# Tail of the attention pipeline: gate scheduling over the last four steps, and a last step split in two halves for mixing, projection, residual and store

A Trainium2 kernel in raw Bass, reviewed for correctness before it was run.

## The reference

~~~python
import numpy as np
import jax
import jax.numpy as jnp
def _softmax(x, axis=-1):
    return jax.nn.softmax(x, axis=axis)
def _gelu(x):
    return jax.nn.gelu(x, approximate=True)
def _silu(x):
    return jax.nn.silu(x)
def _sigmoid(x):
    return jax.nn.sigmoid(x)
def _layernorm(x, axis=-1, eps=1e-05):
    m = jnp.mean(x, axis=axis, keepdims=True)
    v = jnp.var(x, axis=axis, keepdims=True)
    return (x - m) / jnp.sqrt(v + eps)
def _scatter_add(tgt, idx, src, axis=0):
    return tgt.at[idx].add(src)
def _segment_sum(src, seg, n):
    return jax.ops.segment_sum(src, seg, n)
kernel_name = 'mk_conv_preact_d1_conv_nchw128_r2_94fca1'
def setup_inputs(seed: int=0):
    np.random.seed(seed)
    _w = jnp.asarray
    def _rec_inputs():
        import jax
        import jax.numpy as jnp
        _gk = jax.random.key(seed)
        x = -0.000125 + 0.9999 * jax.random.normal(jax.random.fold_in(_gk, 1), (4, 64, 128, 128), jnp.float32)
        return x
    x = _rec_inputs()
    def _L0_conv_setup():
        import jax, jax.numpy as jnp
        import numpy as np
        import math
        B, DIM, H, W = (4, 64, 128, 128)
        HEADS, WS = (4, 8)
        C = DIM // HEADS
        HW = WS * WS
        def _forward(x, w_qkv, b_qkv, w_dw, b_dw, temperature, w_mlp, b_mlp, w_proj, b_proj):
            b, _, h, w = x.shape
            qkv = jnp.einsum('bchw,oc->bohw', x, w_qkv) + b_qkv[None, :, None, None]
            qkv = jax.lax.conv_general_dilated(qkv, w_dw, window_strides=(1, 1), padding=((1, 1), (1, 1)), feature_group_count=3 * DIM, dimension_numbers=('NCHW', 'OIHW', 'NCHW')) + b_dw[None, :, None, None]
            pad_h = (WS - h % WS) % WS
            pad_w = (WS - w % WS) % WS
            qkv = jnp.pad(qkv, ((0, 0), (0, 0), (0, pad_h), (0, pad_w)))
            Hx, Wx = (h + pad_h, w + pad_w)
            h1, w1 = (Hx // WS, Wx // WS)
            qkv = qkv.reshape(b, 3, HEADS, C, h1, WS, w1, WS)
            qkv = qkv.transpose(1, 0, 4, 6, 2, 3, 5, 7).reshape(3, b * h1 * w1, HEADS, C, HW)
            q, k, v = (qkv[0], qkv[1], qkv[2])
            attn = jnp.einsum('nhcx,nhdx->nhcd', q, k) * temperature[None]
            attn = jax.nn.softmax(attn, axis=-1)
            out = jnp.einsum('nhcd,nhdx->nhcx', attn, v)
            gate = jax.nn.gelu(jnp.einsum('nhcx,yx->nhcy', v, w_mlp) + b_mlp, approximate=False)
            out = out * gate
            out = out.reshape(b, h1, w1, HEADS, C, WS, WS)
            out = out.transpose(0, 3, 4, 1, 5, 2, 6).reshape(b, DIM, Hx, Wx)
            out = out[:, :, :h, :w]
            out = jnp.einsum('bchw,oc->bohw', out, w_proj) + b_proj[None, :, None, None]
            return out
        key = jax.random.key(seed)
        ks = jax.random.split(key, 9)
        s = 0.05
        return {'x': jax.random.normal(ks[0], (B, DIM, H, W), jnp.float32), 'w_qkv': jax.random.normal(ks[1], (3 * DIM, DIM), jnp.float32) * s, 'b_qkv': jax.random.normal(ks[2], (3 * DIM,), jnp.float32) * s, 'w_dw': jax.random.normal(ks[3], (3 * DIM, 1, 3, 3), jnp.float32) * s, 'b_dw': jax.random.normal(ks[4], (3 * DIM,), jnp.float32) * s, 'temperature': jnp.ones((HEADS, 1, 1), jnp.float32) / math.sqrt(DIM), 'w_mlp': jax.random.normal(ks[5], (HW, HW), jnp.float32) * s, 'b_mlp': jax.random.normal(ks[6], (HW,), jnp.float32) * s, 'w_proj': jax.random.normal(ks[7], (DIM, DIM), jnp.float32) * s, 'b_proj': jax.random.normal(ks[8], (DIM,), jnp.float32) * s}
    _L0_conv_all = _L0_conv_setup()
    _L0_conv_in = {k: v for k, v in _L0_conv_all.items() if k in ('w_qkv', 'b_qkv', 'w_dw', 'b_dw', 'temperature', 'w_mlp', 'b_mlp', 'w_proj', 'b_proj')}
    del _L0_conv_all
    return {'x': x, 'L0_conv_w_qkv': _L0_conv_in['w_qkv'], 'L0_conv_b_qkv': _L0_conv_in['b_qkv'], 'L0_conv_w_dw': _L0_conv_in['w_dw'], 'L0_conv_b_dw': _L0_conv_in['b_dw'], 'L0_conv_temperature': _L0_conv_in['temperature'], 'L0_conv_w_mlp': _L0_conv_in['w_mlp'], 'L0_conv_b_mlp': _L0_conv_in['b_mlp'], 'L0_conv_w_proj': _L0_conv_in['w_proj'], 'L0_conv_b_proj': _L0_conv_in['b_proj']}
def reference(x, L0_conv_w_qkv, L0_conv_b_qkv, L0_conv_w_dw, L0_conv_b_dw, L0_conv_temperature, L0_conv_w_mlp, L0_conv_b_mlp, L0_conv_w_proj, L0_conv_b_proj):
    import jax
    import jax.numpy as jnp
    def _L0_conv_ref(x, w_qkv, b_qkv, w_dw, b_dw, temperature, w_mlp, b_mlp, w_proj, b_proj):
        import jax, jax.numpy as jnp
        import numpy as np
        import math
        B, DIM, H, W = (4, 64, 128, 128)
        HEADS, WS = (4, 8)
        C = DIM // HEADS
        HW = WS * WS
        def _forward(x, w_qkv, b_qkv, w_dw, b_dw, temperature, w_mlp, b_mlp, w_proj, b_proj):
            b, _, h, w = x.shape
            qkv = jnp.einsum('bchw,oc->bohw', x, w_qkv) + b_qkv[None, :, None, None]
            qkv = jax.lax.conv_general_dilated(qkv, w_dw, window_strides=(1, 1), padding=((1, 1), (1, 1)), feature_group_count=3 * DIM, dimension_numbers=('NCHW', 'OIHW', 'NCHW')) + b_dw[None, :, None, None]
            pad_h = (WS - h % WS) % WS
            pad_w = (WS - w % WS) % WS
            qkv = jnp.pad(qkv, ((0, 0), (0, 0), (0, pad_h), (0, pad_w)))
            Hx, Wx = (h + pad_h, w + pad_w)
            h1, w1 = (Hx // WS, Wx // WS)
            qkv = qkv.reshape(b, 3, HEADS, C, h1, WS, w1, WS)
            qkv = qkv.transpose(1, 0, 4, 6, 2, 3, 5, 7).reshape(3, b * h1 * w1, HEADS, C, HW)
            q, k, v = (qkv[0], qkv[1], qkv[2])
            attn = jnp.einsum('nhcx,nhdx->nhcd', q, k) * temperature[None]
            attn = jax.nn.softmax(attn, axis=-1)
            out = jnp.einsum('nhcd,nhdx->nhcx', attn, v)
            gate = jax.nn.gelu(jnp.einsum('nhcx,yx->nhcy', v, w_mlp) + b_mlp, approximate=False)
            out = out * gate
            out = out.reshape(b, h1, w1, HEADS, C, WS, WS)
            out = out.transpose(0, 3, 4, 1, 5, 2, 6).reshape(b, DIM, Hx, Wx)
            out = out[:, :, :h, :w]
            out = jnp.einsum('bchw,oc->bohw', out, w_proj) + b_proj[None, :, None, None]
            return out
        return _forward(x, w_qkv, b_qkv, w_dw, b_dw, temperature, w_mlp, b_mlp, w_proj, b_proj)
    def _gn(v, G=32, eps=1e-05):
        B_, C_, H_, W_ = v.shape
        g = v.reshape(B_, G, C_ // G, H_, W_)
        m = jnp.mean(g, axis=(2, 3, 4), keepdims=True)
        s = jnp.var(g, axis=(2, 3, 4), keepdims=True)
        return ((g - m) / jnp.sqrt(s + eps)).reshape(v.shape)
    def _ln_c(v, eps=1e-06):
        m = jnp.mean(v, axis=1, keepdims=True)
        s = jnp.var(v, axis=1, keepdims=True)
        return (v - m) / jnp.sqrt(s + eps)
    def _ln_t(v, eps=1e-05):
        m = jnp.mean(v, axis=-1, keepdims=True)
        s = jnp.var(v, axis=-1, keepdims=True)
        return (v - m) / jnp.sqrt(s + eps)
    def _to_tokens(v):
        B_, C_, H_, W_ = v.shape
        return v.reshape(B_, C_, H_ * W_).transpose(0, 2, 1)
    def _from_tokens(t, like):
        B_, C_, H_, W_ = like.shape
        return t.transpose(0, 2, 1).reshape(B_, C_, H_, W_)
    x = x + _L0_conv_ref(_gn(x), L0_conv_w_qkv, L0_conv_b_qkv, L0_conv_w_dw, L0_conv_b_dw, L0_conv_temperature, L0_conv_w_mlp, L0_conv_b_mlp, L0_conv_w_proj, L0_conv_b_proj)
    return x
_drawn_inputs = setup_inputs
def setup_inputs(seed=0):
    import zlib
    import numpy as np
    out = dict(_drawn_inputs(seed))
    spreads = {'L0_conv_temperature': (0.125, 0.6)}
    factors = {'L0_conv_w_qkv': 8.0,
     'L0_conv_b_qkv': 8.0,
     'L0_conv_w_dw': 8.0,
     'L0_conv_b_dw': 8.0,
     'L0_conv_w_mlp': 8.0,
     'L0_conv_b_mlp': 8.0,
     'L0_conv_w_proj': 8.0,
     'L0_conv_b_proj': 64.0}
    for name, (base, spread) in spreads.items():
        noise = np.random.default_rng([zlib.crc32(name.encode()), seed]).standard_normal(out[name].shape)
        drawn = base * np.exp(spread * noise) if base else spread * noise
        out[name] = jnp.asarray(drawn.astype(out[name].dtype))
    for name, factor in factors.items():
        out[name] = (out[name] * factor).astype(out[name].dtype)
    return out
~~~

## The kernel before

This version passed the check below.

Parts that the change does not touch are left out, as marked.

~~~python
from contextlib import ExitStack
import numpy as np
import concourse.bass as bass
from concourse import mybir
ALU = mybir.AluOpType
ACT = mybir.ActivationFunctionType
F32 = mybir.dt.float32
AX_X = mybir.AxisListType.X
B, C, H, W = 4, 64, 128, 128
HEADS, WS = 4, 8
HW = WS * WS
QKV = 3 * C
P = 2 * C
PAIRS = B // 2
TAPS = 9
EPS = 1e-5
BAND = 2 * WS
BANDS = H // BAND
CHUNKS = PAIRS * BANDS
COLS = W // WS
HALF = C // 2
NW = 4 * COLS
BATCH = 4
BATCHES = COLS // BATCH
STEPS = CHUNKS * BATCHES
TAIL = STEPS - BATCHES
PATCH = WS + 2
NPATCH = PATCH * PATCH
EDGES = 9
K = NPATCH + EDGES
FIXED = NPATCH + 3
TOP = FIXED + 3
PIECE = 12
PIECES = QKV // PIECE
WIDE = 2 * BATCH
STAT_ROWS = 512 // W
STATS = H // STAT_ROWS
SPLIT = 16
GATES = 3
LOOKS = (2, 2, 1, 1)
NEG = -3.0e38
TAP_ROWS = 32
PX = 2
TILES = P // TAP_ROWS
BUILDS = HW // (PX * TILES)
def band_of(n):
    return n if n < BANDS else CHUNKS - 1 - n
def rows_used(n):
    return TOP if band_of(n) == 0 else K if band_of(n) == BANDS - 1 else FIXED
def units():
    order = [("mean", 0), ("var", 0)]
    order += [("dw", 0, v) for v in range(3 * HALF // SPLIT)]
    for i in range(STEPS):
        order += fillers(i)
    return {name: at for at, name in enumerate(order)}
def fillers(i):
    n, a = i // BATCHES + 1, i % BATCHES
    if n == CHUNKS:
        return []
    if a < 2:
        fill = [("mix", n, g) for g in range(8 * a, 8 * a + 8)]
    else:
        fill = [("dw", n, v) for v in range(3 * (a - 2), 3 * (a - 2) + 3)]
    if (n, a) == (BANDS - 1, 0):
        fill += [("mean", 1)]
    if (n, a) == (BANDS - 1, 1):
        fill += [("var", 1)]
    return fill
def gates_in(i):
    return (0, 1) if i == 0 else (i + 1, i + 2) if i % 2 and i + 2 < STEPS else ()
def gelus_in(i):
    a = i % BATCHES
    return (0, 1) if i == 0 else (i, i + 1) if a == 2 else gates_in(i) if a == 3 else ()
def looks_until(i):
    return min(i // BATCHES * sum(LOOKS) + sum(LOOKS[:i % BATCHES]), STATS)
def build(nc, x, taps, hot, edges, weights, out):
    with ExitStack() as ctx:
        def sb(name, shape, dt=F32):
            return ctx.enter_context(nc.sbuf_tensor(name, shape, dt))
        def psum(name, shape):
            return ctx.enter_context(nc.psum_tensor(name, shape, F32))
        def sem(name):
            return ctx.enter_context(nc.semaphore(name))
        z = sb("z", [P, QKV, NW])
        dw = sb("dw", [P, QKV, HW])
        qkv = sb("qkv", [P, 2, 3, NW, HALF])
        staged = sb("staged", [P, 2, BAND, W])
        T = sb("T", [P, BAND + 2, W + 2])
        patches = sb("patches", [P, 2, COLS, NPATCH])
        seen = sb("seen", [P, 2, STAT_ROWS, W])
        scores = sb("scores", [P, WIDE, C])
        probs_t = sb("probs_t", [P, WIDE, C])
        v_t = sb("v_t", [P, BATCH * P])
        gate = sb("gate", [P, GATES, 2, BATCH, HW])
        neg_max = sb("neg_max", [P, WIDE])
        total = sb("total", [P, WIDE])
# ... lines 97 to 101 left out
        zeros = sb("zeros", [P, 2 * (BAND + 2)])
        norm = sb("norm", [P, PAIRS, 2])
        sizes = (P, P, HW, 2 * P, QKV, C, HW, 1)
        consts = sb("consts", [P, sum(sizes)])
        at = [sum(sizes[:n]) for n in range(len(sizes) + 1)]
# ... lines 107 to 129 left out
        staged_in = [sem("staged_in0"), sem("staged_in1")]
        stored = [sem("stored0"), sem("stored1")]
        zeroed = sem("zeroed")
        taps_ready = sem("taps_ready")
# ... lines 134 to 145 left out
        seen_done = sem("seen_done")
        patches_ready = sem("patches_ready")
        gate_done = sem("gate_done")
        scores_done = sem("scores_done")
        v_t_done = sem("v_t_done")
        mix_done = sem("mix_done")
        proj_done = sem("proj_done")
        masked = sem("masked")
        max_ready = sem("max_ready")
        shifted = sem("shifted")
        exp_ready = sem("exp_ready")
        total_ready = sem("total_ready")
        inv_ready = sem("inv_ready")
        probs_ready = sem("probs_ready")
        probs_t_ready = sem("probs_t_ready")
        v_t_ready = sem("v_t_ready")
        gate_biased = sem("gate_biased")
        gate_ready = sem("gate_ready")
        table_loaded = sem("table_loaded")
        mixed_ready = sem("mixed_ready")
        out_ready = sem("out_ready")
        narrow_scores = scores[:].rearrange("p w d -> p (w d)")[:, 0:WIDE * HALF].rearrange("p (w d) -> p w d", d=HALF)
        narrow_probs_t = probs_t[:].rearrange("p w d -> p (w d)")[:, 0:WIDE * HALF].rearrange("p (w d) -> p w d", d=HALF)
        def scores_of(i):
            return narrow_scores if i >= TAIL else scores[:]
        def probs_of(i):
            return narrow_probs_t if i >= TAIL else probs_t[:]
        number = units()
        halves = x.rearrange("(j b) c h w -> j (b c) h w", j=PAIRS)
        bands = out.rearrange("(j b) c h w -> j (b c) h w", j=PAIRS)
        def wait_full(engine, unit):
            engine.wait_ge(full[number[unit] % 2], number[unit] // 2 + 1)
        def wait_free(engine, unit):
            engine.wait_ge(free[number[unit] % 2], number[unit] // 2 + 1)
        def buffer(unit):
            return number[unit] % 2
        def band_rows(n):
            top = band_of(n) * BAND - 1
            return max(top, 0), min(top + BAND + 2, H), max(-top, 0)
        def evacuate_first(engine, copy, g):
            engine.wait_ge(first_full[g % 4], g // 4 + 1)
            copy(z[0:NPATCH, :, 4 * g:4 * g + 4].rearrange("p c (b t) -> p c b t", t=2),
                 quarter[g % 4][0:NPATCH, :, 0:2 * QKV].rearrange("p t (b c) -> p c b t", b=2)
                 ).then_inc(first_free[g % 4], 1)
        def evacuate_mix(engine, copy, n, g):
            unit = ("mix", n, g)
            wait_full(engine, unit)
            copy(z[0:NPATCH, :, 4 * g:4 * g + 4].rearrange("p c (b t) -> p c b t", t=2),
                 work[buffer(unit)][0:NPATCH, :, 0:2 * QKV].rearrange("p t (b c) -> p c b t", b=2)
                 ).then_inc(free[buffer(unit)], 1)
        def evacuate_dw(engine, copy, n, v):
            unit = ("dw", n, v)
            if n > 1:
                engine.wait_ge(v_t_done, (n - 1) * BATCHES)
            wait_full(engine, unit)
            kind, at = kind_of(v)
# ... lines 202 to 208 left out
        def _(sp):
            def load_t(n):
                sp.wait_ge(patches_ready, n)
                lo, hi, to = band_rows(n)
                sp.dma_start(T[:, to:to + hi - lo, 1:1 + W], halves[n // BANDS, :, lo:hi, :]).then_inc(t_in, 16)
            def prefill(n):
                if n < 2:
                    sp.wait_ge(seen_done, 2 * BANDS)
                else:
                    sp.wait_ge(stored[n % 2], (n // 2) * 16)
                rows = slice(band_of(n) * BAND, (band_of(n) + 1) * BAND)
                sp.dma_start(staged[:, n % 2], halves[n // BANDS, :, rows, :]).then_inc(staged_in[n % 2], 16)
            def load_seen(i):
                for p in range(looks_until(i), looks_until(i + 1)):
                    if p >= 2:
                        sp.wait_ge(seen_done, 2 * BANDS + p - 1)
                    rows = slice(p * STAT_ROWS, (p + 1) * STAT_ROWS)
                    sp.dma_start(seen[:, p % 2], halves[1, :, rows, :]).then_inc(seen_in[p % 2], 16)
            def top_rows(which, p):
                wait_full(sp, ("dw", which * BANDS, 5))
                piece = slice(p * PIECE * NW, (p + 1) * PIECE * NW)
                sp.dma_start(z[FIXED:TOP].rearrange("p c w -> p (c w)")[:, piece],
                             edges[EDGES + 3 * which:EDGES + 3 * which + 3, piece]).then_inc(edges_in, 16)
            def store(n):
                sp.wait_ge(out_ready, (n + 1) * BATCHES)
                rows = slice(band_of(n) * BAND, (band_of(n) + 1) * BAND)
                sp.dma_start(bands[n // BANDS, :, rows, :], staged[:, n % 2]).then_inc(stored[n % 2], 16)
            for n in range(BANDS - 1):
                sp.dma_start(first[n], halves[0, :, n * BAND:(n + 1) * BAND, :]).then_inc(x_in[n], 16)
            sp.dma_start(first[-1][:, 0:BAND // 2], halves[0, :, H - BAND:H - BAND // 2, :]).then_inc(x_in[-1], 16)
            sp.dma_start(first[-1][:, BAND // 2:], halves[0, :, H - BAND // 2:, :]).then_inc(x_last, 16)
            sp.wait_ge(x_last, 16)
            sp.dma_start(z[NPATCH:K].rearrange("p c w -> p (c w)"), edges[0:EDGES]).then_inc(edges_in, 16)
            prefill(0)
            prefill(1)
            load_t(1)
            load_seen(0)
            for n in range(CHUNKS):
                if n + 2 < CHUNKS:
                    load_t(n + 2)
                if n:
                    store(n - 1)
                load_seen(BATCHES * n + 1)
                if n and n + 1 < CHUNKS:
                    prefill(n + 1)
                load_seen(BATCHES * n + 2)
                load_seen(BATCHES * n + 3)
                load_seen(BATCHES * n + 4)
                if 0 < n % BANDS < 5:
                    for p in range(4):
                        top_rows(n // BANDS, 4 * (n % BANDS - 1) + p)
            last = CHUNKS - 1
            for a in range(BATCHES):
                sp.wait_ge(out_ready, last * BATCHES + a + 1)
                columns = slice(a * BATCH * WS, (a + 1) * BATCH * WS)
                sp.dma_start(bands[PAIRS - 1, :, 0:BAND, columns],
                             staged[:, last % 2, :, columns]).then_inc(stored[last % 2], 16)
            sp.wait_ge(stored[0], 16 * (CHUNKS // 2))
            sp.wait_ge(stored[1], 16 * (CHUNKS // 2 - 1 + BATCHES))
        @block.gpsimd
        def _(pool):
            nc.gpsimd.memset(zeros[:], 0.0).then_inc(zeroed, 1)
        @block.scalar
        def _(act):
            act.dma_start(tap_w[:], taps).then_inc(taps_in, 16)
            act.dma_start(hot_b, hot).then_inc(hot_in, 16)
            act.dma_start(consts[:], weights).then_inc(consts_in, 16)
            def copy(to, of):
                return nc.scalar.activation(to, of, ACT.Copy)
            def evacuate_build(m):
                act.wait_ge(built, m + 1)
                px = PX * TILES
                copy(dw[0:K, :, m * px:(m + 1) * px].rearrange("p c (r x) -> p c r x", x=PX),
                     banks[m % 2][0:K, :, 0:PX * QKV].rearrange("p r (x c) -> p c r x", x=PX)).then_inc(dw_ready, 1)
            def deviation(pair):
                wait_free(act, ("var", pair))
                nc.scalar.activation(small[:, 3:4], small[:, 2:3], ACT.Sqrt).then_inc(deviated, 1)
            def exponent(i):
                act.wait_ge(shifted, i + 1)
                nc.scalar.activation(scores_of(i), scores_of(i), ACT.Exp).then_inc(exp_ready, 1)
            def v_up(i):
                act.wait_ge(v_t_done, i + 1)
                if i:
                    act.wait_ge(mix_done, i)
                nc.scalar.activation(v_t[:], turn_ps, ACT.Copy).then_inc(v_t_ready, 1)
            def gelu(j):
                act.wait_ge(gate_biased, j + 1)
                nc.scalar.activation(gate[:, j % GATES], gate[:, j % GATES], ACT.Gelu).then_inc(gate_ready, 1)
            def exp_table(k):
                if k:
# ... lines 299 to 361 left out
        def _(dve):
            links = [0]
            def copy(to, of):
                return nc.vector.tensor_copy(to, of)
            def link(ins):
# ... lines 367 to 369 left out
            def aggregate(pair):
                dve.wait_ge(seen_done, 2 * BANDS + pair * STATS)
                nc.vector.bn_aggr(mean_var[:], stats[:].rearrange("p n k -> p (n k)")).then_inc(aggregated, 1)
            def centre(pair):
                unit = ("mean", pair)
                wait_full(dve, unit)
                mean = norm[:, pair, 0:1]
                nc.vector.tensor_copy(mean, work[buffer(unit)][:, 0, 0:1]).then_inc(free[buffer(unit)], 1)
                wait_free(dve, unit)
                link(nc.vector.tensor_tensor(small[:, 0:1], mean_var[:, 0:1], mean, ALU.subtract))
                nc.vector.scalar_tensor_tensor(small[:, 1:2], small[:, 0:1], small[:, 0:1], mean_var[:, 1:2],
                                               op0=ALU.mult, op1=ALU.add).then_inc(centred, 1)
            def variance(pair):
                unit = ("var", pair)
                wait_full(dve, unit)
                nc.vector.tensor_scalar(small[:, 2:3], work[buffer(unit)][:, 0, 0:1], EPS, None,
                                        ALU.add).then_inc(free[buffer(unit)], 1)
            def normaliser(pair):
                dve.wait_ge(deviated, pair + 1)
# ... lines 389 to 393 left out
            def pad(edge, pair):
                size = edge.shape[1] * edge.shape[2]
                over = zeros[:, 0:size] if size <= 2 * (BAND + 2) else zeros[:, 0:1].to_broadcast([P, size])
                over = over.rearrange("p (r c) -> p r c", r=edge.shape[1])
                link(nc.vector.tensor_scalar(edge, over, norm[:, pair, 0:1], None, ALU.add))
            def pads(n):
                pair, band = n // BANDS, band_of(n)
                if n:
                    dve.wait_ge(t_in, n * 16)
                else:
                    dve.wait_ge(zeroed, 1)
                    dve.wait_ge(first_copied, 1)
# ... lines 406 to 412 left out
                if n == 1:
                    dve.wait_ge(first_full[3], COLS // 4)
                if n > 1:
                    wait_full(dve, ("mix", n - 1, COLS - 1))
            def normalise(n, b, at=0, size=COLS):
                pair = n // BANDS
                rows = T[:, b * WS:b * WS + PATCH, at * WS:]
                line = rows.ap[1][0]
                windows = bass.AP(rows.tensor, rows.offset, [rows.ap[0], [WS, size], [line, PATCH], [1, PATCH]])
                last = nc.vector.tensor_scalar(patches[:, b, at:at + size].rearrange("p w (r c) -> p w r c", r=PATCH),
                                               windows, norm[:, pair, 0:1], norm[:, pair, 1:2], ALU.subtract, ALU.mult)
                if b == 1:
                    last.then_inc(patches_ready if at + size == COLS else half_ready, 1)
            def look(p):
                dve.wait_ge(seen_in[p % 2], (p // 2 + 1) * 16)
                nc.vector.bn_stats(stats[:, p], seen[:, p % 2]).then_inc(seen_done, 1)
            def mix(i):
                dve.wait_ge(mix_done, i + 1)
                dve.wait_ge(gate_ready, i + 1)
                held = gate[:, i % GATES].rearrange("p b g y -> p b (g y)")
                nc.vector.tensor_tensor(held, pair_ps[:, :, 0:BATCH * HW], held, ALU.mult).then_inc(mixed_ready, 1)
            def scores_up(i):
                dve.wait_ge(scores_done, i + 1)
                if i:
                    dve.wait_ge(probs_t_ready, i)
                here = scores_of(i)
                size, mask = (HALF, head_mask[:]) if i >= TAIL else (C, other_head)
                over = [P, 2, BATCH, size]
                nc.vector.tensor_tensor(here.rearrange("p (h g) d -> p h g d", h=2),
                                        score_ps[:, :, 0:BATCH * size].rearrange("p h (g d) -> p h g d", d=size),
                                        mask.unsqueeze(1).unsqueeze(1).to_broadcast(over),
                                        ALU.add).then_inc(masked, 1)
                dve.wait_ge(masked, i + 1)
                nc.vector.tensor_reduce(neg_max[:], here, AX_X, ALU.max, negate=True).then_inc(max_ready, 1)
                dve.wait_ge(max_ready, i + 1)
                nc.vector.tensor_tensor(here, here, neg_max[:].unsqueeze(2).to_broadcast([P, WIDE, size]),
                                        ALU.add).then_inc(shifted, 1)
            def gate_up(j):
                dve.wait_ge(gate_done, j + 1)
                if j >= GATES:
                    dve.wait_ge(proj_done, j - GATES + 1)
                nc.vector.tensor_tensor(
                    gate[:, j % GATES], gate_ps.rearrange("p b (g y) -> p b g y", y=HW),
                    b_mlp.unsqueeze(1).unsqueeze(1).to_broadcast([P, 2, BATCH, HW]), ALU.add).then_inc(gate_biased, 1)
            def divide(i):
                dve.wait_ge(exp_ready, i + 1)
                here = scores_of(i)
                nc.vector.tensor_reduce(total[:], here, AX_X, ALU.add).then_inc(total_ready, 1)
                dve.wait_ge(total_ready, i + 1)
                nc.vector.reciprocal(inv_total[:], total[:]).then_inc(inv_ready, 1)
                dve.wait_ge(inv_ready, i + 1)
                nc.vector.tensor_tensor(here, here, inv_total[:].unsqueeze(2).to_broadcast([P, WIDE, here.shape[2]]),
                                        ALU.mult).then_inc(probs_ready, 1)
            def turn(i):
                dve.wait_ge(probs_ready, i + 1)
                if i:
                    dve.wait_ge(mix_done, i)
                nc.vector.transpose(probs_of(i).rearrange("p w d -> p (w d)"),
                                    scores_of(i).rearrange("p w d -> p (w d)")).then_inc(probs_t_ready, 1)
            def residual(i):
                n, a = i // BATCHES, i % BATCHES
                dve.wait_ge(proj_done, i + 1)
                dve.wait_ge(staged_in[n % 2], (n // 2 + 1) * 16)
                to = staged[:, n % 2, :, a * BATCH * WS:(a + 1) * BATCH * WS]
                nc.vector.scalar_tensor_tensor(to, proj_ps.rearrange("p (r c) -> p r c", r=BAND),
                                               b_proj, to, op0=ALU.add, op1=ALU.add).then_inc(out_ready, 1)
            dve.wait_ge(taps_in, 16)
            wide = tap_w
            nc.vector.tensor_tensor(wide[:, 0], wide[:, 0], wide[:, 1], ALU.mult).then_inc(taps_ready, 1)
            dve.wait_ge(taps_ready, 1)
            nc.vector.tensor_tensor(wide[:, 0], wide[:, 0], wide[:, 2], ALU.mult).then_inc(taps_ready, 1)
            for n in range(BANDS):
                dve.wait_ge(x_in[n], 16)
                for r in range(BAND // STAT_ROWS):
                    if n == BANDS - 1 and r == BAND // STAT_ROWS // 2:
                        dve.wait_ge(x_last, 16)
                    last = nc.vector.bn_stats(stats[:, n * (BAND // STAT_ROWS) + r],
                                              first[n][:, r * STAT_ROWS:(r + 1) * STAT_ROWS])
                last.then_inc(seen_done, 2)
            dve.wait_ge(consts_in, 16)
            link(nc.vector.tensor_tensor(head_mask[:], other_head[:, 0:HALF], other_head[:, HALF:], ALU.max))
# ... lines 494 to 508 left out
            for i in range(STEPS):
                n, a = i // BATCHES + 1, i % BATCHES
                if i:
                    mix(i - 1)
                if i == TAIL:
                    break
                if (n, a) == (BANDS - 1, 1):
# ... lines 516 to 518 left out
                scores_up(i)
                now = gates_in(i)
                if now:
                    gate_up(now[0])
                elif i:
                    residual(i - 1)
                divide(i)
                turn(i)
                if now:
                    if i:
                        residual(i - 1)
                    gate_up(now[1])
                if n < CHUNKS and a == 2:
                    evacuate_dw(dve, copy, n, 1)
                if (n, a) == (BANDS - 1, 2):
                    normaliser(1)
                if a == 2 and n + 1 < CHUNKS:
                    pads(n + 1)
                    normalise(n + 1, 0)
                if a == 3 and n + 1 < CHUNKS:
                    normalise(n + 1, 1)
                for p in range(looks_until(i), looks_until(i + 1)):
                    look(p)
                if looks_until(i) < STATS <= looks_until(i + 1):
                    aggregate(1)
            scores_up(TAIL)
            residual(TAIL - 1)
            divide(TAIL)
            turn(TAIL)
            scores_up(TAIL + 1)
            for i in range(TAIL + 1, STEPS):
                mix(i - 1)
                now = gates_in(i)
                if now:
                    gate_up(now[0])
                divide(i)
                residual(i - 1)
                turn(i)
                if now:
                    gate_up(now[1])
                if i + 1 < STEPS:
                    scores_up(i + 1)
            mix(STEPS - 1)
            residual(STEPS - 1)
        @block.tensor
        def _(pe):
            def take(unit):
                if number[unit] > 1:
                    pe.wait_ge(free[buffer(unit)], number[unit] // 2)
                return work[buffer(unit)]
            def build_dw(m):
                if m > 1:
                    pe.wait_ge(dw_ready, m - 1)
                for x in range(PX):
                    for r in range(TILES):
                        rows = slice(r * TAP_ROWS, (r + 1) * TAP_ROWS)
                        last = nc.tensor.matmul(banks[m % 2][0:K, r, x * QKV:(x + 1) * QKV],
                                                hot_b[rows, m * PX + x, :], tap_w[rows, 0], start=True, stop=True)
                last.then_inc(built, 1)
            def idle_products(count):
                for _ in range(count):
                    nc.tensor.matmul(rest_ps[:, 0, 0:QKV], group_mean, w1, start=True, stop=True)
            def group_mean_of(pair):
                unit = ("mean", pair)
                to = take(unit)
                pe.wait_ge(aggregated, pair + 1)
                nc.tensor.matmul(to[:, 0, 0:1], group_mean, mean_var[:, 0:1], start=True,
                                 stop=True).then_inc(full[buffer(unit)], 1)
            def group_var_of(pair):
                unit = ("var", pair)
                to = take(unit)
                pe.wait_ge(centred, pair + 1)
                nc.tensor.matmul(to[:, 0, 0:1], group_mean, small[:, 1:2], start=True,
                                 stop=True).then_inc(full[buffer(unit)], 1)
            def mix_channels(n, g):
                unit = ("mix", n, g)
                to = take(unit)
                if g == 0:
                    pe.wait_ge(patches_ready, n + 1)
                mix_group(to, g).then_inc(full[buffer(unit)], 1)
            def mix_group(to, g):
                for b in range(2):
                    for t in range(2):
# ... lines 602 to 617 left out
            def depthwise(n, v):
# ... lines 619 to 623 left out
                if v == 0 and n:
                    wait_free(pe, ("mix", n, COLS - 2))
                    wait_free(pe, ("mix", n, COLS - 1))
                if v == 0:
                    pe.wait_ge(edges_in, 16 * (1 + PIECES * sum(n >= m for m in (BANDS - 1, CHUNKS - 1))))
                used = rows_used(n)
                kind, at = kind_of(v)
                for m in range(SPLIT):
                    for h in range(2):
                        c = kind * C + h * HALF + at + m
                        last = nc.tensor.matmul(to[h * HW:(h + 1) * HW, m // 8, m % 8 * NW:(m % 8 + 1) * NW],
                                                dw[0:used, c, :], z[0:used, c, :], start=True, stop=True)
                last.then_inc(full[buffer(unit)], 1)
            def fill(units):
                for unit in units:
# ... lines 639 to 654 left out
            def score(i):
                if i:
                    pe.wait_ge(masked, i)
                    pe.wait_ge(gate_biased, max(j for m in range(i) for j in gates_in(m)) + 1)
                if i >= TAIL:
                    return score_narrow(i)
                for g in range(BATCH):
                    q, k = windows(i, g)[:, 0], windows(i, g)[:, 1]
                    for b in range(2):
                        pair = slice(b * C, (b + 1) * C)
                        for h in range(2):
                            rows = slice(h * HW, (h + 1) * HW)
                            last = nc.tensor.matmul(score_ps[pair, h, g * C:(g + 1) * C], q[rows, pair], k[rows, pair],
                                                    start=True, stop=True)
                last.then_inc(scores_done, 1)
            def score_narrow(i):
                for g in range(BATCH):
                    q, k = windows(i, g)[:, 0], windows(i, g)[:, 1]
                    for w in range(4):
                        block = slice(w * HALF, (w + 1) * HALF)
                        for h in range(2):
                            rows = slice(h * HW, (h + 1) * HW)
                            last = nc.tensor.matmul(score_ps[block, h, g * HALF:(g + 1) * HALF], q[rows, block],
                                                    k[rows, block], start=True, stop=True, tile_position=(h * HW, w * HALF))
                last.then_inc(scores_done, 1)
            def gates(j, i):
                pe.wait_ge(masked, i + 1)
                if j:
                    pe.wait_ge(gate_biased, j)
                if j // BATCHES > i // BATCHES:
                    wait_free(pe, ("dw", j // BATCHES, 0))
                    wait_free(pe, ("dw", j // BATCHES, 1))
                for g in range(BATCH):
                    for b in range(2):
                        for h in range(2):
                            rows = slice(h * HW, (h + 1) * HW)
                            last = nc.tensor.matmul(gate_ps[side(b, h), b, g * HW:(g + 1) * HW],
                                                    windows(j, g)[rows, 2, b * C:(b + 1) * C], mlp[rows],
                                                    start=True, stop=True)
                last.then_inc(gate_done, 1)
            def turn_v(i):
                if i:
                    pe.wait_ge(mixed_ready, i)
                for g in range(BATCH):
                    last = nc.tensor.transpose(pair_ps[:, 0, g * P:(g + 1) * P], windows(i, g)[:, 2], ident)
                last.then_inc(v_t_done, 1)
            def apply_probs(i):
                pe.wait_ge(v_t_ready, i + 1)
                pe.wait_ge(probs_t_ready, i + 1)
                if i:
                    pe.wait_ge(out_ready, i)
                if i >= TAIL:
                    return apply_narrow(i)
                for g in range(BATCH):
                    for h in range(2):
                        at = slice((2 * g + h) * HW, (2 * g + h + 1) * HW)
                        for b in range(2):
                            rows = slice(b * C, (b + 1) * C)
                            last = nc.tensor.matmul(pair_ps[side(b, h), b, g * HW:(g + 1) * HW],
                                                    probs_t[rows, h * BATCH + g, :], v_t[rows, at],
                                                    start=True, stop=True)
                last.then_inc(mix_done, 1)
            def apply_narrow(i):
                for g in range(BATCH):
                    for h in range(2):
                        at = slice((2 * g + h) * HW, (2 * g + h + 1) * HW)
                        for w in range(4):
                            b, t = divmod(w, 2)
                            rows = slice(w * HALF, (w + 1) * HALF)
                            to = (h ^ b) * HW + t * HALF
                            last = nc.tensor.matmul(pair_ps[to:to + HALF, b, g * HW:(g + 1) * HW],
                                                    narrow_probs_t[rows, h * BATCH + g, :], v_t[rows, at],
                                                    start=True, stop=True, tile_position=(w * HALF, to))
                last.then_inc(mix_done, 1)
            def project(i):
                pe.wait_ge(mixed_ready, i + 1)
                for b in range(2):
                    last = nc.tensor.matmul(proj_ps[:, b * 4 * HW:(b + 1) * 4 * HW], proj[:, b * P:(b + 1) * P],
                                            gate[:, i % GATES, b].rearrange("p g (r c) -> p r g c", c=WS),
                                            start=True, stop=True)
                last.then_inc(proj_done, 1)
            pe.wait_ge(hot_in, 16)
            pe.wait_ge(taps_ready, 2)
            for m in range(BUILDS):
                build_dw(m)
            pe.wait_ge(dw_ready, BUILDS)
            pe.wait_ge(consts_in, 16)
            idle_products(18)
            group_mean_of(0)
            group_var_of(0)
            idle_products(6)
            for g in range(COLS):
                mix_first(g)
            for v in range(6):
                depthwise(0, v)
            for i in range(TAIL):
                units_now = fillers(i)
                now = gates_in(i)
                cut = (2, 4, 6) if i % BATCHES < 2 else (0, 1, 3) if i % BATCHES == 2 else (1, 2, 3)
                if i % BATCHES == 0:
                    qkv_of(i // BATCHES)
                if i == 0:
                    fill(units_now[:cut[0]])
                score(i)
                if i:
                    fill(units_now[:cut[0]])
                if now:
                    gates(now[0], i)
                if i:
                    project(i - 1)
                turn_v(i)
                fill(units_now[cut[0]:cut[1]])
                if now:
                    gates(now[1], i)
                fill(units_now[cut[1]:cut[2]])
                apply_probs(i)
                fill(units_now[cut[2]:])
            qkv_of(CHUNKS - 1)
            score(TAIL)
            for i in range(TAIL, STEPS):
                now = gates_in(i)
                if now:
                    gates(now[0], i)
                project(i - 1)
                turn_v(i)
                if now:
                    gates(now[1], i)
                if i + 1 < STEPS:
                    score(i + 1)
                apply_probs(i)
            project(STEPS - 1)
_ORDER = ("x", "taps", "hot", "edges", "weights")
def _hot():
    hot = np.zeros((TAP_ROWS, HW, K), np.float32)
    for y in range(WS):
        for x in range(WS):
            at = hot[:, y * WS + x]
            for tap in range(TAPS):
                dy, dx = divmod(tap, 3)
                at[tap, (y + dy) * PATCH + x + dx] = 1
                left, right = x == 0 and dx == 0, x == WS - 1 and dx == 2
                top, bottom = y == 0 and dy == 0, y == WS - 1 and dy == 2
                at[TAPS + tap, NPATCH:] = (1, -left, -right, -top, top and left, top and right,
                                           -bottom, bottom and left, bottom and right)
            at[2 * TAPS, NPATCH] = 1
    return hot.reshape(TAP_ROWS, BUILDS, TILES, PX, K).transpose(2, 0, 1, 3, 4).reshape(P, BUILDS * PX * K)
def _edges():
    w = np.arange(NW)
    g, b = w // 4, w // 2 % 2
    left, right, top, bottom = g == 0, g == COLS - 1, b == 0, b == 1
    top_rows = [top, top & left, top & right]
    rows = [w >= 0, left, right, *top_rows, bottom, bottom & left, bottom & right]
    rows += [w < 0] * 3 + top_rows
    return np.repeat(np.stack(rows)[:, None].astype(np.float32), QKV, 1).reshape(EDGES + 6, QKV * NW)
def _other_head():
    head = np.arange(P) % C // (C // HEADS)
    return np.where(head[:, None] == head[None, :C], 0.0, NEG).astype(np.float32)
def kernel(x, L0_conv_w_qkv, L0_conv_b_qkv, L0_conv_w_dw, L0_conv_b_dw, L0_conv_temperature, L0_conv_w_mlp,
           L0_conv_b_mlp, L0_conv_w_proj, L0_conv_b_proj):
    import concourse.bacc as _bacc
    from concourse.bass_utils import run_bass_kernel_spmd as _run
    def everywhere(row):
        return np.broadcast_to(row, (P, row.size))
    w_qkv, w_dw = np.asarray(L0_conv_w_qkv), np.asarray(L0_conv_w_dw).reshape(QKV, TAPS)
    b_qkv, b_dw = np.asarray(L0_conv_b_qkv), np.asarray(L0_conv_b_dw)
# ... lines 820 to 847 left out
    for name in _ORDER:
        a = np.ascontiguousarray(arrays[name])
        given[f"in_{name}"] = a
        args.append(nc.dram_tensor(f"in_{name}", a.shape, mybir.dt.from_np(a.dtype), kind="ExternalInput").ap())
    args.append(nc.dram_tensor("out_y", (B, C, H, W), F32, kind="ExternalOutput").ap())
# ... lines 853 to 855 left out
~~~

## The change

The change shortens the end of the kernel. The gate products for steps 62 and 63 move to earlier places in steps 60 and 61, so that they no longer sit on the critical path of the tail. The last step is cut into its two row halves: `finish` mixes, `project_last` projects, and each half's residual and store start as soon as that half is ready. Three new semaphores, `last_mixed`, `last_projected` and `last_out`, carry the half-by-half handoff between VectorE, TensorE and the SP queue.

~~~diff
--- before.py
+++ after.py
@@ -66,9 +66,11 @@
     if (n, a) == (BANDS - 1, 1):
         fill += [("var", 1)]
     return fill
 def gates_in(i):
-    return (0, 1) if i == 0 else (i + 1, i + 2) if i % 2 and i + 2 < STEPS else ()
+    if i >= TAIL:
+        return (i + 2,) if i < TAIL + 2 else ()
+    return (0, 1) if i == 0 else (i + 1, i + 2) if i % 2 else ()
 def gelus_in(i):
     a = i % BATCHES
     return (0, 1) if i == 0 else (i, i + 1) if a == 2 else gates_in(i) if a == 3 else ()
 def looks_until(i):
@@ -163,8 +165,11 @@
         gate_ready = sem("gate_ready")
         table_loaded = sem("table_loaded")
         mixed_ready = sem("mixed_ready")
         out_ready = sem("out_ready")
+        last_mixed = sem("last_mixed")
+        last_projected = sem("last_projected")
+        last_out = sem("last_out")
         narrow_scores = scores[:].rearrange("p w d -> p (w d)")[:, 0:WIDE * HALF].rearrange("p (w d) -> p w d", d=HALF)
         narrow_probs_t = probs_t[:].rearrange("p w d -> p (w d)")[:, 0:WIDE * HALF].rearrange("p (w d) -> p w d", d=HALF)
         def scores_of(i):
             return narrow_scores if i >= TAIL else scores[:]
@@ -257,15 +262,21 @@
                 if 0 < n % BANDS < 5:
                     for p in range(4):
                         top_rows(n // BANDS, 4 * (n % BANDS - 1) + p)
             last = CHUNKS - 1
-            for a in range(BATCHES):
+            for a in range(BATCHES - 1):
                 sp.wait_ge(out_ready, last * BATCHES + a + 1)
                 columns = slice(a * BATCH * WS, (a + 1) * BATCH * WS)
                 sp.dma_start(bands[PAIRS - 1, :, 0:BAND, columns],
                              staged[:, last % 2, :, columns]).then_inc(stored[last % 2], 16)
+            columns = slice((BATCHES - 1) * BATCH * WS, W)
+            for b in range(2):
+                sp.wait_ge(last_out, b + 1)
+                rows = slice(b * WS, (b + 1) * WS)
+                sp.dma_start(bands[PAIRS - 1, :, rows, columns],
+                             staged[:, last % 2, rows, columns]).then_inc(stored[last % 2], 16)
             sp.wait_ge(stored[0], 16 * (CHUNKS // 2))
-            sp.wait_ge(stored[1], 16 * (CHUNKS // 2 - 1 + BATCHES))
+            sp.wait_ge(stored[1], 16 * (CHUNKS // 2 - 1 + BATCHES + 1))
         @block.gpsimd
         def _(pool):
             nc.gpsimd.memset(zeros[:], 0.0).then_inc(zeroed, 1)
         @block.scalar
@@ -430,8 +441,23 @@
                 dve.wait_ge(mix_done, i + 1)
                 dve.wait_ge(gate_ready, i + 1)
                 held = gate[:, i % GATES].rearrange("p b g y -> p b (g y)")
                 nc.vector.tensor_tensor(held, pair_ps[:, :, 0:BATCH * HW], held, ALU.mult).then_inc(mixed_ready, 1)
+            def finish():
+                i = STEPS - 1
+                n = CHUNKS - 1
+                columns = slice((BATCHES - 1) * BATCH * WS, W)
+                dve.wait_ge(mix_done, i + 1)
+                dve.wait_ge(gate_ready, i + 1)
+                for b in range(2):
+                    held = gate[:, i % GATES, b].rearrange("p g y -> p (g y)")
+                    nc.vector.tensor_tensor(held, pair_ps[:, b, 0:BATCH * HW], held, ALU.mult).then_inc(last_mixed, 1)
+                for b in range(2):
+                    dve.wait_ge(last_projected, b + 1)
+                    to = staged[:, n % 2, b * WS:(b + 1) * WS, columns]
+                    of = proj_ps[:, b * BATCH * HW:(b + 1) * BATCH * HW]
+                    nc.vector.scalar_tensor_tensor(to, of.rearrange("p (r c) -> p r c", r=WS), b_proj, to,
+                                                   op0=ALU.add, op1=ALU.add).then_inc(last_out, 1)
             def scores_up(i):
                 dve.wait_ge(scores_done, i + 1)
                 if i:
                     dve.wait_ge(probs_t_ready, i)
@@ -542,25 +568,22 @@
                 if looks_until(i) < STATS <= looks_until(i + 1):
                     aggregate(1)
             scores_up(TAIL)
             residual(TAIL - 1)
+            gate_up(TAIL + 2)
             divide(TAIL)
             turn(TAIL)
             scores_up(TAIL + 1)
             for i in range(TAIL + 1, STEPS):
                 mix(i - 1)
-                now = gates_in(i)
-                if now:
-                    gate_up(now[0])
                 divide(i)
                 residual(i - 1)
+                if i == TAIL + 1:
+                    gate_up(TAIL + 3)
                 turn(i)
-                if now:
-                    gate_up(now[1])
                 if i + 1 < STEPS:
                     scores_up(i + 1)
-            mix(STEPS - 1)
-            residual(STEPS - 1)
+            finish()
         @block.tensor
         def _(pe):
             def take(unit):
                 if number[unit] > 1:
@@ -732,8 +755,15 @@
                     last = nc.tensor.matmul(proj_ps[:, b * 4 * HW:(b + 1) * 4 * HW], proj[:, b * P:(b + 1) * P],
                                             gate[:, i % GATES, b].rearrange("p g (r c) -> p r g c", c=WS),
                                             start=True, stop=True)
                 last.then_inc(proj_done, 1)
+            def project_last():
+                i = STEPS - 1
+                for b in range(2):
+                    pe.wait_ge(last_mixed, b + 1)
+                    nc.tensor.matmul(proj_ps[:, b * 4 * HW:(b + 1) * 4 * HW], proj[:, b * P:(b + 1) * P],
+                                     gate[:, i % GATES, b].rearrange("p g (r c) -> p r g c", c=WS),
+                                     start=True, stop=True).then_inc(last_projected, 1)
             pe.wait_ge(hot_in, 16)
             pe.wait_ge(taps_ready, 2)
             for m in range(BUILDS):
                 build_dw(m)
@@ -771,19 +801,18 @@
                 fill(units_now[cut[2]:])
             qkv_of(CHUNKS - 1)
             score(TAIL)
             for i in range(TAIL, STEPS):
-                now = gates_in(i)
-                if now:
-                    gates(now[0], i)
+                if i == TAIL + 1:
+                    gates(TAIL + 3, i)
                 project(i - 1)
                 turn_v(i)
-                if now:
-                    gates(now[1], i)
+                if i == TAIL:
+                    gates(TAIL + 2, i)
                 if i + 1 < STEPS:
                     score(i + 1)
                 apply_probs(i)
-            project(STEPS - 1)
+            project_last()
 _ORDER = ("x", "taps", "hot", "edges", "weights")
 def _hot():
     hot = np.zeros((TAP_ROWS, HW, K), np.float32)
     for y in range(WS):
~~~

## The check

The check is the build for the chip, then a run in the instruction-level simulator with its race detector on. The run must end, and the outputs must be finite and agree with the reference within bounds. The ways it can end:

A. it passes
B. a data race: two accesses to the same memory (SBUF, PSUM or DRAM) that nothing orders, a PSUM bank conflict among them
C. a semaphore race: a wait that different increments can meet, or an increment or clear that is not ordered with a wait and can change what the wait sees
D. deadlock or hang: instructions wait on each other for ever, whether the build finds the cycle, the simulator stops, or the run times out
E. NaN or inf turns up in an output or on the way
F. wrong values: finite, but they differ from the reference by more than the check allows
G. a read of memory that was never written or still holds another tile's data, or an access out of bounds
H. the build refuses the kernel: no space, an operand or instruction that the hardware rules do not allow, or a check of the builder such as low-precision accumulation
I. the chip stops the program with an error

## The review, before the run

Constants: STEPS = 64, TAIL = 60, CHUNKS = 16, GATES = 3.

**Gate schedule.** `gates_in` now gives (60, 61) at step 59, (62,) at 60, (63,) at 61, and nothing after that. `gelus_in(62)` and `gelus_in(63)` are unchanged.
- `gate_up(62)` waits for `proj_done` 60. `project(59)` supplies it and precedes `gates(62, 60)` on TensorE.
- `gate_up(63)` waits for `proj_done` 61, which `residual(60)` has already awaited. Slots 2 and 0 are therefore free.
- `score(61)` waits for `gate_biased` 63 and `score(62)` for 64. VectorE reaches each `gate_up` call without needing the score that waits for it, so there is no cycle.
- `gates(62, 60)` waits for `masked` 61 and `gate_biased` 62; `gates(63, 61)` waits for 62 and 63. The score and gate banks stay ordered.
- ScalarE's tail is not shown. Every `gate_biased` increment comes no later in VectorE's order than before, so it should not stall.

**Counts.** `out_ready` and `mixed_ready` now stop at 63. The largest visible waits are 15*4+3 = 63 and 63. `stored[1]` gets 7 whole stores, 3 column stores and 2 half stores, 12*16 in all, which matches `CHUNKS // 2 - 1 + BATCHES + 1`. Each new semaphore has one producer and reaches 2.

**Shapes.** A half of `proj_ps` is 256 columns, which is 8 rows by 32 columns and matches `staged[:, n % 2, b * WS:(b + 1) * WS, columns]`. `staged_in` was already awaited by the earlier residuals of chunk 15 on VectorE. The half stores touch disjoint rows. The arithmetic is the old arithmetic in halves, so numerics do not change.

**PSUM in the last step, the place to trust least.** The definitions are elided, but use fixes the layout.
- Two work buffers of `[P, 2, 512]` take four banks, leaving four.
- `pair_ps` needs two: `turn_v` fills 512 columns of `pair_ps[:, 0]`, and `apply_probs` puts its row tiles b in separate banks.
- `score_ps` keeps its row tiles h apart in two more, and `gate_ps` shares those two. That explains the `masked` and `gate_biased` guards.
- `proj_ps`, a full 512 columns, must then overlay a pair bank. It cannot be bank 0, because `turn_v(i)` follows `project(i - 1)` without waiting for the residual. So it is `pair_ps[:, 1]`, which fits `pe.wait_ge(out_ready, i)` in `apply_probs`.

The old `project` waited for one `mixed_ready` increment covering both halves. The new `project_last` does `pe.wait_ge(last_mixed, b + 1)`. For b = 0 it starts after only `pair_ps[:, 0, 0:256]` has been consumed, and it writes `proj_ps[:, 0:256]`. On the derived layout those are the bytes of `pair_ps[:, 1, 0:256]`, which VectorE's second `held` multiply is reading at that moment. Nothing orders the two, so the second half's mix can read projection output.

A second overlap does not depend on that layout. `proj_ps` is 512 fp32 columns, one 2 KiB bank. After `last_projected` reaches 1, VectorE reads columns 0:256 in `scalar_tensor_tensor`. TensorE's b = 1 matmul, gated only by `last_mixed` 2, writes columns 256:512 of the same bank and partitions. The Trainium skill's "PSUM — Partial Sum Buffer" says that two engines on one bank and quadrant collide even at disjoint columns. VectorE could wait for `last_projected` 2 before the first residual, or the halves could use separate banks.

The earlier code avoided both overlaps: `project` waits for one `mixed_ready` increment covering both halves and increments only on its last matmul, and `residual` waits for that.

If the race went unreported, the first overlap could still give wrong values in the last 32 columns.

Chances: A 5%, B 87%, C 1%, D 2%, E 0.5%, F 3%, G 0.5%, H 0.5%, I 0.5%.

Forecast: B.

## The result

The version failed with a data race.

~~~text
PsumBankConflict: PSUM bank conflict (core 0): PE WRITE(rest_ps) and the earlier DVE READ(rest_ps) both use PSUM bank 5, partitions 0-31, and nothing orders them: the earlier instruction is DVE instruction #791 and engine PE is only synchronized with DVE instructions through #790. Two engines may not access one 2048-byte PSUM bank within the same 32-partition quadrant at the same time, reads included and whether or not their bytes overlap (here partitions 0-127 on DVE and 0-127 on PE): the bank is one single-ported RAM per partition and the hardware does not arbitrate. On trn2 the NEFF runs to completion and NRT reports TRAINIUM_NC_ERROR_TYPE_PSUM_COLLISION (NRT_EXEC_COMPLETED_WITH_ERR, code 1004), a colliding read can return corrupted data and a colliding Activation or DVE write is mostly dropped; measured for every pairing of a PE write, an Activation read or write and a DVE read or write in one block, clean across quadrants and across banks. Order the two with a semaphore wait, or put them on different banks. (neuron-cc's scheduler fences such pairs, in a pass concourse does not run; Tile serializes the accesses to each PSUM bank.)
Prior Instruction I-3449 : DVE TensorTensor out=[dt.float32@gate_set+256:[[1536, 128], [1, 256]]] in=[dt.float32@rest_ps_set+512:[[2048, 128], [1, 256]], dt.float32@gate_set+256:[[1536, 128], [1, 256]]] op=AluOpType.mult  update:S[last_mixed]++1
Current Instruction I-12322 :  PE Matmult wait:S[last_mixed]>=1 out=[dt.float32@rest_ps_set+512:[[2048, 128], [1, 256]]] in=[dt.float32@gate_set:[[1536, 128], [8, 8], [64, 4], [1, 8]], dt.float32@consts_set+320:[[897, 128], [1, 128]]] start_tensor_calc=True stop_tensor_calc=True tile_size=(128, 128) tile_position=(0, 0)  update:S[last_projected]++1
~~~

## The repair

A later version passed the same check. Against the failing version:

~~~diff
--- before.py
+++ after.py
@@ -448,19 +448,19 @@
                 columns = slice((BATCHES - 1) * BATCH * WS, W)
                 dve.wait_ge(mix_done, i + 1)
                 dve.wait_ge(gate_ready, i + 1)
                 for b in range(2):
                     held = gate[:, i % GATES, b].rearrange("p g y -> p (g y)")
                     nc.vector.tensor_tensor(held, pair_ps[:, b, 0:BATCH * HW], held, ALU.mult).then_inc(last_mixed, 1)
                 for b in range(2):
                     dve.wait_ge(last_projected, b + 1)
                     to = staged[:, n % 2, b * WS:(b + 1) * WS, columns]
-                    of = proj_ps[:, b * BATCH * HW:(b + 1) * BATCH * HW]
+                    of = pair_ps[:, b, BATCH * HW:]
                     nc.vector.scalar_tensor_tensor(to, of.rearrange("p (r c) -> p r c", r=WS), b_proj, to,
                                                    op0=ALU.add, op1=ALU.add).then_inc(last_out, 1)
             def scores_up(i):
                 dve.wait_ge(scores_done, i + 1)
                 if i:
                     dve.wait_ge(probs_t_ready, i)
                 here = scores_of(i)
                 size, mask = (HALF, head_mask[:]) if i >= TAIL else (C, other_head)
                 over = [P, 2, BATCH, size]
@@ -754,19 +754,19 @@
                 for b in range(2):
                     last = nc.tensor.matmul(proj_ps[:, b * 4 * HW:(b + 1) * 4 * HW], proj[:, b * P:(b + 1) * P],
                                             gate[:, i % GATES, b].rearrange("p g (r c) -> p r g c", c=WS),
                                             start=True, stop=True)
                 last.then_inc(proj_done, 1)
             def project_last():
                 i = STEPS - 1
                 for b in range(2):
                     pe.wait_ge(last_mixed, b + 1)
-                    nc.tensor.matmul(proj_ps[:, b * 4 * HW:(b + 1) * 4 * HW], proj[:, b * P:(b + 1) * P],
+                    nc.tensor.matmul(pair_ps[:, b, BATCH * HW:], proj[:, b * P:(b + 1) * P],
                                      gate[:, i % GATES, b].rearrange("p g (r c) -> p r g c", c=WS),
                                      start=True, stop=True).then_inc(last_projected, 1)
             pe.wait_ge(hot_in, 16)
             pe.wait_ge(taps_ready, 2)
             for m in range(BUILDS):
                 build_dw(m)
             pe.wait_ge(dw_ready, BUILDS)
             pe.wait_ge(consts_in, 16)
             idle_products(18)
~~~

## Which parts matter

Each of these was run through the same check:

- only the part of the repair at lines 457 to 457 (from `of = proj_ps[:, b * BATCH * HW:(b + 1) * BATCH * HW]`) of the failing version: failed with a data race, as before
- only the part of the repair at lines 763 to 763 (from `nc.tensor.matmul(proj_ps[:, b * 4 * HW:(b + 1) * 4 * HW], proj[:, b * `) of the failing version: failed with a data race ("PsumBankConflict: PSUM bank conflict (core 0): DVE READ(rest_ps) and the earlier PE WRITE(rest_ps) both use PSUM bank 5, partitions 0-31, and nothing orders them: the earlier instruction is PE instruction #7772 and engine DVE is only synchronized with PE instructions through #7771. Two engines may not access one 2048-byte PSUM bank within the same 32-partition quadrant at the same time, reads included and whether or not their bytes overlap (here partitions 0-127 on PE and 0-127 on DVE): the bank is one single-ported RAM per partition and the hardware doe")

## Why

**The fault.** `project_last` starts the projection of a half as soon as that half is mixed:

`pe.wait_ge(last_mixed, b + 1)`

`nc.tensor.matmul(proj_ps[:, b * 4 * HW:(b + 1) * 4 * HW], ...`

For b = 0 the wait is met once VectorE has finished the first multiply in `finish`, which reads `pair_ps[:, 0, 0:256]`. The b = 1 multiply, which reads `pair_ps[:, 1, 0:256]`, follows on VectorE, and nothing makes the b = 0 matmul wait for it.

The tool message shows that the two tensors share memory. The VectorE read is `rest_ps_set+512` over 256 columns, with gate operand `gate_set+256`. Step 63 uses gate slot 63 % 3 = 0, so offset 256 is b = 1. The TensorE write is also `rest_ps_set+512` over 256 columns, with gate operand `gate_set` at offset 0, and it waits for `S[last_mixed]>=1`; that is b = 0. So `proj_ps[:, 0:256]` and `pair_ps[:, 1, 0:256]` are the same bytes of PSUM bank 5. TensorE is synchronised through VectorE #790, the b = 0 multiply; #791 is the b = 1 multiply.

**Why the earlier version was ordered.** `mix` read both halves in one instruction and incremented `mixed_ready` once. `project` waited for that increment, so bank 5 had been consumed before any projection wrote it.

**A second overlap in the same bank.** `proj_ps` holds both projected halves in 512 fp32 columns, one 2 KiB bank. The first residual waits for `last_projected` 1 and reads that bank while the b = 1 matmul may write it. The run stopped at the first conflict, so this one is not reported for the failing version.

**The repair.** Half b is projected into `pair_ps[:, b, BATCH * HW:]` and its residual reads from there.
- Half 0 now writes bank 4. Its mixed input in bank 4 was consumed before `last_mixed` 1, while the b = 1 multiply reads only bank 5.
- Half 1 writes bank 5 after `last_mixed` 2, when both multiplies are done.
- The first residual reads bank 4 after `last_projected` 1, while TensorE may write bank 5. The second reads bank 5 after `last_projected` 2.

Columns 256:512 of `pair_ps[:, 0]` last held the transposed v of `turn_v(63)`. `apply_probs` waits for `v_t_ready` before it, so the copy out precedes both projections.

This is a cure: in the last step every TensorE write and VectorE read of one bank is now ordered, and the half-by-half overlap is kept.

**Both lines are needed.**
- With only the `of = ...` line, TensorE still writes `proj_ps`, and the check fails as before.
- With only the matmul line, the first conflict goes, but the residual still reads `proj_ps` in bank 5. The tool reports a VectorE read against PE #7772 with synchronisation only through #7771. A residual that had waited for `last_projected` 2 would be ordered with both matmuls, so this is the b = 0 residual against the b = 1 matmul into `pair_ps[:, 1, 256:]`. In this variant the b = 0 residual also reads a region that the projection no longer fills; the b = 1 residual's columns are still the ones that the b = 1 matmul writes.

**Not involved.** The repair touches neither `gates_in`, the moved `gates` and `gate_up` calls, the split stores nor the counts on `stored`, `last_mixed`, `last_projected` and `last_out`. With them unchanged the later version passes.

**Not settled.** No run shows what values the failing version would produce. Waiting for `last_mixed` 2 before both matmuls and for `last_projected` 2 before both residuals should also order the bank, at the price of the overlap; not run.

## On a chip

It can fail there too: the Trainium skill's "PSUM — Partial Sum Buffer" states that two engines on one bank and quadrant at once are not arbitrated, that the run ends with status 1004, and that colliding reads mostly return wrong data. Here the matmul also overwrites the very bytes the second multiply still needs, so that half of the last step could be wrong even without a collision in one cycle. How often it would happen in this kernel was not measured.

## The review in hindsight

The review was right in letter and in place. The deciding step was working out where `proj_ps` lies although its definition is left out: four banks remain beside the work buffers, a full 512-column `proj_ps` must overlay a pair bank, and bank 0 is ruled out because "`turn_v(i)` follows `project(i - 1)` without waiting for the residual". That gave `pair_ps[:, 1]`, and the message confirms it: both accesses are at `rest_ps_set+512`, in bank 5.

It then asked what one `last_mixed` increment covers compared with the old single `mixed_ready`, and named the pair of instructions the tool reports.

It also named the overlap of the first residual with the second matmul. The run of the matmul line alone shows a conflict between those same two instructions, in the same bank.

One limit: the remedy it gives, waiting "for `last_projected` 2 before the first residual" or separate banks, is stated for the second overlap only. That wait would leave the reported conflict in place. Separate banks help with the first as well only if half 0 avoids the bank that the b = 1 multiply still reads, as the repair does.

## What to carry to other kernels

When one step is split so that a consumer starts after the first part, list every region the old single wait protected, including memory that the consumer's output shares with the producer's later inputs. Map PSUM views to physical banks and order engines by bank and quadrant: disjoint columns of one bank still conflict. When halves are pipelined between two engines, check for each half which bank it is written to and whether the other engine may still be reading or writing that bank, inputs not yet consumed included; a bank per half does not help if it is one that the other engine still reads. When a half moves to another bank, check that its writer and its reader moved together.
